# A change to a kernel

A Trainium2 kernel in raw Bass. Each change is traced through the code before it is run; then its result is given, and at the end why.

## The inputs

The reference program's inputs, by name, type and shape:

~~~text
x: float32 [16, 128, 128]
ctx_1024: float32 [16, 128, 128]
L0_xattn_Wq: float32 [128, 128]
L0_xattn_bq: float32 [128]
L0_xattn_Wk: float32 [128, 128]
L0_xattn_bk: float32 [128]
L0_xattn_Wv: float32 [128, 128]
L0_xattn_bv: float32 [128]
L0_xattn_Wo: float32 [128, 128]
L0_xattn_bo: float32 [128]
L0_ffn_Wqkv: float32 [6, 128, 3072]
L0_ffn_q_scale: float32 [6, 64]
L0_ffn_k_scale: float32 [6, 64]
L0_ffn_Wo: float32 [6, 1024, 128]
L0_ffn_ln_g: float32 [6, 128]
L0_ffn_ln_b: float32 [6, 128]
L0_ffn_W1: float32 [6, 128, 682]
L0_ffn_b1: float32 [6, 682]
L0_ffn_W2: float32 [6, 341, 128]
L0_ffn_b2: float32 [6, 128]
L1_xattn_Wq_c: float32 [128, 128]
L1_xattn_bq_c: float32 [128]
L1_xattn_Wk_s: float32 [128, 128]
L1_xattn_bk_s: float32 [128]
L1_xattn_Wv_s: float32 [128, 128]
L1_xattn_bv_s: float32 [128]
L1_xattn_Wq_s: float32 [128, 128]
L1_xattn_bq_s: float32 [128]
L1_xattn_Wk_c: float32 [128, 128]
L1_xattn_bk_c: float32 [128]
L1_xattn_Wv_c: float32 [128, 128]
L1_xattn_bv_c: float32 [128]
L1_xattn_Wg: float32 [128, 256]
L1_xattn_bg: float32 [128]
L1_ffn_wqkv: float32 [2, 128, 1536]
L1_ffn_q_scale: float32 [2, 64]
L1_ffn_k_scale: float32 [2, 64]
L1_ffn_wo: float32 [2, 512, 128]
L1_ffn_ln_g: float32 [2, 128]
L1_ffn_ln_b: float32 [2, 128]
L1_ffn_w1: float32 [2, 128, 682]
L1_ffn_b1: float32 [2, 682]
L1_ffn_w2: float32 [2, 341, 128]
L1_ffn_b2: float32 [2, 128]
~~~

## The kernel

This version passes the check below. Parts that the changes do not touch are left out, as marked.

~~~python
from contextlib import ExitStack
import numpy as np
import concourse.bass as bass
from concourse import mybir
ALU = mybir.AluOpType
ACT = mybir.ActivationFunctionType
F32 = mybir.dt.float32
I32 = mybir.dt.int32
BF16 = mybir.dt.bfloat16
AX = mybir.AxisListType
P = 128
NB = 16
# ... lines 13 to 24 left out
RSQ = 11
# ... lines 26 to 47 left out
def build(nc, A, out):
# ... lines 49 to 56 left out
    with ExitStack() as ctx:
        sb = lambda name, shape, dt=F32: ctx.enter_context(nc.sbuf_tensor(name, shape, dt))
# ... lines 59 to 121 left out
        ftok = quads(fcen)
# ... lines 123 to 132 left out
        fy = [sb(f"fy{i}", [P, 4]) for i in range(4)]
        f_st = sb("f_st", [P, 4, 6])
        f_mv = sb("f_mv", [P, 4, 2])
# ... lines 136 to 140 left out
        rstd = sb("rstd", [P, NB])
# ... lines 142 to 151 left out
        LN = {n: sem("ln_" + n) for n in "mean cen sq var bc xn".split()}
        ln_rsqrt = sem("ln_rsqrt")
        FF = {n: sem("ff_" + n) for n in "x in tok st mv rstd bc xn aff up ge gelu hid y z outer".split()}
# ... lines 155 to 166 left out
        PHASES = [dict(net=0, lo=0, hi=96, per_layer=16, layer0=0, depth=6, inner=1024, pre="L0_ffn_",
# ... lines 168 to 175 left out
        def nth(i, p):
            return p + 1 if i == 0 else p + 1 - PHASES[1]["lo"]
# ... lines 178 to 184 left out
        def ff_phase(ph, s):
            t = s - ph["lo"]
            first, steps, groups = (7, 4, 24) if ph["net"] == 0 else (5, 2, 8)
            if t < first:
                return -1, -1, -1
            g, c = divmod(t - first, steps)
            f = 4 * ph["layer0"] + g
            return c, f if g < groups else -1, f - 1 if 1 <= g <= groups else -1
# ... lines 193 to 204 left out
        def pe_broadcast(k, o):
            for j in range(4):
                b = 4 * k + j
                mm = nc.tensor.transpose(bank4[o][:, j, :], rstd[:, b:b + 1].to_broadcast([P, P]), ident[:])
# ... lines 209 to 213 left out
        def dve_centre(dve, m, k, o, src):
            b = slice(k * BLK, (k + 1) * BLK)
            dve.wait_ge(LN["mean"], m * 4 + (k + 1))
            nc.vector.tensor_tensor(cen[:, b], src[:, b], bank[o][:], ALU.subtract).then_inc(LN["cen"], 1)
        def rsqrt(dve, i, before, var_sem, T, o, b0, b1_, at_):
            c = slice(b0, b1_)
            if i == 0:
                dve.wait_ge(var_sem, before + 1)
# ... lines 222 to 224 left out
            dve.wait_ge(T, before * RSQ + i)
            if i == 1:
                ins = nc.vector.tensor_scalar(lt_y[0][:, c].bitcast(I32), lt_s[:, c].bitcast(I32), -0.5, MAGIC,
                                              ALU.mult, ALU.add)
            else:
                n, part = divmod(i - 2, 3)
                y = lt_y[n][:, c]
                if part == 0:
                    ins = nc.vector.scalar_tensor_tensor(out=lt_a[:, c], in0=y, scalar=-0.5, in1=y, op0=ALU.mult, op1=ALU.mult)
                elif part == 1:
                    ins = nc.vector.tensor_tensor(lt_b[:, c], lt_a[:, c], lt_s[:, c], ALU.mult)
                else:
                    dst = lt_y[n + 1] if n < 2 else rstd
                    ins = nc.vector.scalar_tensor_tensor(out=dst[:, c], in0=lt_b[:, c], scalar=1.5, in1=y,
                                                         op0=ALU.add, op1=ALU.mult)
            ins.then_inc(T, 1)
        def dve_normalise(dve, m, k, o, dst):
            b = slice(k * BLK, (k + 1) * BLK)
            dve.wait_ge(LN["bc"], m * 4 + (k + 1))
            nc.vector.tensor_tensor(dst[:, b], cen[:, b], bank[o][:], ALU.mult).then_inc(LN["xn"], 1)
# ... lines 245 to 253 left out
        def g_broadcast(pe, n, k, o):
            pe.wait_ge(ln_rsqrt, (n + 3) * RSQ)
# ... lines 256 to 259 left out
        def g_centre(dve, n, k, o):
            dve.wait_ge(LN["mean"], NBLK + n + 1)
            nc.vector.tensor_tensor(g_cen[n % 2], group(base_x, k), bank[o][:], ALU.subtract).then_inc(LN["cen"], 1)
        def g_newton(dve, n, k, o):
            for i in range(RSQ):
                rsqrt(dve, i, n + 2, LN["var"], ln_rsqrt, o, 4 * k, 4 * k + 4, 0)
        def g_normalise(dve, n, k, o):
            dve.wait_ge(LN["bc"], NBLK + n + 1)
            nc.vector.tensor_tensor(group(z, k), g_cen[n % 2], bank[o][:], ALU.mult).then_inc(LN["xn"], 1)
# ... lines 269 to 289 left out
        def x_subtract(dve, t, b):
            dve.wait_ge(X0["mx%d" % t], 2 * b + 1)
            at(dve, X0["pt%d" % t], b - 1)
            nc.vector.tensor_tensor(x_p[t][b % 2], bank4[t], x_mx[b % 2][:, 4 * t:4 * t + 4].unsqueeze(2).to_broadcast([P, 4, P]),
                                    ALU.subtract).then_inc(X0["mx%d" % t], 1)
        block = ctx.enter_context(nc.Block())
        @block.sync
        def _(sp):
# ... lines 298 to 320 left out
            def load_scales(ph, layer):
                for j, n in enumerate(("q_scale", "k_scale")):
                    sp.dma_start(qks[:, j, :], A[ph["pre"] + n][layer - ph["layer0"]].rearrange("(o d) -> o d", o=1).to_broadcast([P, DH])
# ... lines 324 to 350 left out
            def weights_part(layer, part):
                ph = PHASES[0] if layer < 6 else PHASES[1]
# ... lines 353 to 389 left out
            def shifted_batch(ph, p):
                for i in range(1 if ph["net"] == 0 else 2):
# ... lines 392 to 397 left out
                    else:
                        sp.wait_ge(LN["xn"], (1 if ph["net"] == 0 else 3) * NBLK + b // 4 + 1)
# ... lines 400 to 447 left out
            sp_phase(PHASES[0])
            next_weights(7)
            sp_phase(PHASES[1])
# ... lines 451 to 466 left out
        def _(pe):
# ... lines 468 to 480 left out
            def first_broadcast(k, o):
                pe.wait_ge(ln_rsqrt, RSQ * (1 if k == 0 else 2))
# ... lines 483 to 491 left out
            def x_queries(k, o):
                pe.wait_ge(LN["xn"], k + 1)
# ... lines 494 to 529 left out
            def x_step(s):
# ... lines 531 to 555 left out
                if s == 7:
                    pe.wait_ge(ln_rsqrt, 2 * RSQ + 1)
                if s == 8:
                    pe.wait_ge(LN["xn"], NBLK + 1)
# ... lines 560 to 568 left out
            def pe_phase(ph):
                lo, hi, inner, ni = ph["lo"], ph["hi"], ph["inner"], ph["net"]
                live = lambda p: lo <= p < hi
                def project_in(i, p, part, o, name):
                    w, off = layer_of(ph, p) % 2, part * inner + (512 * i if ni == 0 else 0)
                    src = hs[i if ni else 0][p % 4]
                    nc.tensor.matmul(bank[o][:], src[:], wqkv[w][:, off:off + 512], start=True, stop=True
                                     ).then_inc(AT[name] if part < 2 else AT[name][i], 1)
                def queries(i, p):
                    u = i if ni else 0
                    pe.wait_ge(AT["hs"][u][p % 2], 32 * ((p - lo * u) // 2 + 1))
                    project_in(i, p, 0, 0, "q")
                def keys(i, p):
                    u = i if ni else 0
# ... lines 583 to 659 left out
                def project_out(p, units, name):
# ... lines 661 to 666 left out
                    for k in range(n):
                        i, j = units[k // 4], k % 4
                        mm = nc.tensor.matmul(bank4[7][:, 0, :], wo[w][:, i, j, :] if ni == 0 else wo[w][:, j // 2, j % 2, :],
                                              o_t[i][:, j * P:(j + 1) * P], start=(k == 0), stop=(k == n - 1))
                    mm.then_inc(AT["y"][name], 1)
                def normal_free(s):
                    at(pe, nt, RSQ * min(s, hi))
# ... lines 674 to 680 left out
                def ff_channels(f, s):
                    normal_free(s)
                    at(pe, FF["z"], f)
                    pe.wait_ge(FF["xn"], 2 * f + 2)
                    for j in range(4):
                        mm = nc.tensor.transpose(bank4[2][:, j, :], ftok[:, j, :], ident[:])
# ... lines 687 to 724 left out
                def feed_forward_0(s, slot_):
                    if 1 <= s < 7:
                        group_norm(s, slot_)
                    c, f, before = ff_phase(ph, s)
                    if c == 0 and f >= 0 and slot_ == 0:
                        ff_tokens(f, s)
                    if c == 0 and before >= 0 and slot_ == 1:
                        ff_down(before, s)
                    if c == 1 and f >= 0 and slot_ == 0:
                        ff_channels(f, s)
                    if c == 1 and f >= 0 and slot_ > 0:
                        ff_gate(f, slot_ - 1, s)
                    if c == 2 and f >= 0 and slot_ == 0:
                        ff_gate(f, 2, s)
                    if c == 2 and f >= 0 and slot_ == 2:
                        ff_up(f, 0, s)
                    if c == 3 and f >= 0 and slot_ < 2:
                        ff_up(f, 1 + slot_, s)
# ... lines 743 to 752 left out
                def feed_forward_1(s, slot_):
                    if s - lo in (1, 3):
                        group_norm_1(s, slot_)
                    c, f, before = ff_phase(ph, s)
                    if c == 0 and f >= 0 and slot_ == 0:
                        ff_tokens(f, s)
                    if c == 0 and before >= 0 and slot_ == 1:
                        ff_down(before, s)
# ... lines 761 to 768 left out
                def step_0(s):
# ... lines 770 to 794 left out
                    feed_forward_0(s, 0)
# ... lines 796 to 820 left out
                    feed_forward_0(s, 1)
# ... lines 822 to 847 left out
                    feed_forward_0(s, 2)
# ... lines 849 to 870 left out
                def step_1(s):
# ... lines 872 to 965 left out
                return (step_0, feed_forward_0) if ni == 0 else (step_1, project_out)
            def y_first_projections(p):
                pe.wait_ge(LN["xn"], 2 * NBLK + p // 2 + 1)
# ... lines 969 to 972 left out
            def y_second_projections(p):
                pe.wait_ge(LN["xn"], 2 * NBLK + max(p // 2 + 1, 2))
# ... lines 975 to 1009 left out
            def y_gate(p):
                pe.wait_ge(YP["oe"], 2 * p + 2)
                at(pe, YP["ge"], p)
                if p == 0:
                    pe.wait_ge(LN["xn"], NBLK + 7)
# ... lines 1015 to 1040 left out
            def half_broadcast(h, o):
                pe.wait_ge(FF["rstd"], RSQ * (32 + h))
                for j in range(2):
                    mm = nc.tensor.transpose(bank4[o][:, j, :], fy[3][:, 2 * h + j:2 * h + j + 1].to_broadcast([P, P]), ident[:])
# ... lines 1045 to 1105 left out
            t0, ff0 = pe_phase(PHASES[0])
            t1, project_out = pe_phase(PHASES[1])
            def between(s, part):
                if (s, part) == (1, 1):
                    ff0(99, 0)
                    ff0(99, 1)
                if (s, part) == (1, 2):
                    ff0(99, 2)
                if (s, part) == (2, 1):
                    ff0(100, 0)
                    pe.wait_ge(FF["outer"], 3)
                    g_mean(pe, 6, 2, 6)
                if (s, part) == (2, 2):
                    g_var(pe, 6, 2, 6)
                    ff0(100, 1)
                if (s, part) == (3, 0):
                    g_broadcast(pe, 6, 2, 6)
                    ff0(100, 2)
                if (s, part) == (3, 1):
                    ff0(101, 0)
                if (s, part) == (4, 0):
                    ff0(101, 2)
                if s == 4 and part > 0:
                    ff0(102, part - 1)
                if (s, part) == (5, 0):
                    ff0(103, 1)
# ... lines 1132 to 1138 left out
                if s in (7, 9):
                    n = 8 + (s - 7) // 2
                    if part == 0:
                        pe.wait_ge(LN["xn"], NBLK + n)
# ... lines 1143 to 1189 left out
            pe.wait_ge(LN["xn"], 1)
# ... lines 1191 to 1196 left out
            pe.wait_ge(LN["xn"], 2)
            x_keys(2, 4)
            pe.wait_ge(LN["xn"], 3)
            x_values_in(2, 5)
            pe.wait_ge(LN["xn"], 4)
# ... lines 1202 to 1216 left out
            for s in range(98):
                t0(s)
            y_step(0)
            t0(98)
            for s in range(1, 10):
                y_step(s)
            t1(96)
            y_step(10)
            y_step(11)
            for s in range(97, 112 + 2):
                t1(s)
# ... lines 1228 to 1231 left out
        def _(act):
# ... lines 1233 to 1250 left out
            def masks():
                act.wait_ge(ld_c, 80)
                nc.scalar.activation(ident_b[:], ident[:], ACT.Copy).then_inc(XP["act"], 1)
                for n in range(2):
                    for a in range(2):
                        w = DH if n == 0 else P
                        o = 2 * DH * n + w * a
                        nc.scalar.activation(mask_b[n][:, a], mask_f[:, o:o + w].unsqueeze(1).to_broadcast([P, 4, w]), ACT.Copy
# ... lines 1259 to 1306 left out
            def act_phase(ph):
                lo, hi, ni = ph["lo"], ph["hi"], ph["net"]
# ... lines 1309 to 1350 left out
                def outputs(i, p):
                    act.wait_ge(AT["o"][i], p + 1)
                    if ni == 0:
# ... lines 1354 to 1356 left out
                    if ni == 0:
# ... lines 1358 to 1379 left out
                def step_0(s):
                    c, f, before = ff_phase(ph, s)
# ... lines 1382 to 1421 left out
                def step_1(s):
                    c, f, before = ff_phase(ph, s)
# ... lines 1424 to 1466 left out
                return (step_0, ff_tokens, ff_affine, ff_gelu) if ni == 0 else (step_1, outputs)
# ... lines 1468 to 1504 left out
            def half_affine(h):
                act.wait_ge(FF["xn"], 62 + h + 1)
# ... lines 1507 to 1538 left out
            t0, ff0_tokens, ff0_affine, ff0_gelu = act_phase(PHASES[0])
            t1, outputs = act_phase(PHASES[1])
# ... lines 1541 to 1572 left out
            for s in range(98):
                t0(s)
            y_step(0)
            t0(98)
            for s in range(1, 10):
                y_step(s)
            t1(96)
            y_step(10)
            y_step(11)
            for s in range(97, 112 + 2):
                t1(s)
                if s >= 112:
                    output(s - 112, s - 112)
            tail(outputs)
        @block.gpsimd
        def _(pool):
            nc.gpsimd.memset(mean_w[:], 1.0 / P).then_inc(c_pool, 1)
            for i in range(2):
                for j in range(4):
                    nc.gpsimd.memset(hs[i][j][:], 0.0).then_inc(c_pool, 1)
            nc.gpsimd.memset(fx[:], 0.0).then_inc(c_pool, 1)
            pool.wait_ge(ld_c, 80)
            def rotary_scales(layer):
                w, hd = layer % 2, DH // 2
                pool.wait_ge(ld_rot, 32 * (layer + 1))
                last = 96 + 8 * (layer - 7) if layer > 7 else 16 * (layer - 1)
                at(pool, AT["rq"], 2 * last)
                at(pool, AT["rk"], 2 * last)
                for c in range(2):
                    nc.gpsimd.tensor_tensor(rot[w][:, 2 * c, :], rot_c[0 if layer < 6 else 1][:, 2 * c, :], qks[:, c, :], ALU.mult)
                    for a in range(2):
                        ins = nc.gpsimd.tensor_tensor(rot[w][:, 2 * c + 1, a * hd:(a + 1) * hd],
                                                      rot_c[0 if layer < 6 else 1][:, 2 * c + 1, a * hd:(a + 1) * hd],
                                                      qks[:, c, (1 - a) * hd:(2 - a) * hd], ALU.mult)
                ins.then_inc(rot_done, 1)
            for s in range(NB + 1):
                if s >= 1:
                    b = s - 1
                    at(pool, X0["vs"], b - 1)
                    pool.wait_ge(XP["act"], V_READY[b // 4])
                    nc.gpsimd.tensor_tensor(x_vm[b % 2], batch(x_v, b).unsqueeze(1).to_broadcast([P, 4, P]), v_mask[:], ALU.mult
                                            ).then_inc(X0["vm"], 1)
                if s < NB:
                    at(pool, X0["s"], 2 * s - 2)
                    pool.wait_ge(XP["dve"], K_READY[s // 4])
                    nc.gpsimd.tensor_tensor(x_km[s % 2], batch(x_k, s).unsqueeze(1).to_broadcast([P, 4, P]),
                                            head_m[:].unsqueeze(2).to_broadcast([P, 4, P]), ALU.mult).then_inc(X0["km"], 1)
                if s == 4:
                    rotary_scales(0)
            def pool_phase(ph):
                lo, hi, ni = ph["lo"], ph["hi"], ph["net"]
                live = lambda p: lo <= p < hi
                def add(i, p, c):
                    pool.wait_ge(AT["rk" if c else "rq"], un(i, p))
                    t = rc[i][c][p % 2]
                    nc.gpsimd.tensor_tensor(t, t, rs[i][c], ALU.add).then_inc(AT["ak" if c else "aq"][i], 1)
                def normal(i, p, c):
                    pool.wait_ge(AT["ak" if c else "aq"][i], p + 1)
                    pool.wait_ge(nt, RSQ * (p + 1))
                    t = heads(rc[i][c][p % 2])
                    nc.gpsimd.tensor_tensor(t, t, rnorm[p % 2][:, i, HU * c:HU * c + HU].unsqueeze(2).to_broadcast([P, HU, DH]),
                                            ALU.mult).then_inc(AT["mk" if c else "mq"][i], 1)
                def divide_all(i, p):
                    pool.wait_ge(AG["ri"][i][0], p + 1)
# ... lines 1637 to 1649 stand in the diff
                    nc.gpsimd.tensor_tensor(t, t, ainv[p % 2][:, i, 4 * g:4 * g + 4].unsqueeze(2).to_broadcast([P, 4, P]),
                                            ALU.mult).then_inc(AG["dv"][i][g], 1)
                def step_0(s):
                    if live(s - 1):
                        add(1, s - 1, 0)
                        normal(0, s - 1, 0)
                        normal(1, s - 1, 1)
                        normal(1, s - 1, 0)
                        normal(0, s - 1, 1)
                    if live(s):
                        add(0, s, 0)
                    if live(s - 2):
                        divide_all(0, s - 2)
                    if live(s):
                        add(0, s, 1)
# ... lines 1665 to 1673 stand in the diff
                    if live(s - 1):
                        normal(0, s - 1, 0)
                        normal(0, s - 1, 1)
                    if live(s):
                        add(0, s, 1)
                    if live(s - 2):
                        divide(1, s - 2, 0)
                    if live(s - 1):
                        normal(1, s - 1, 1)
                    if live(s - 2):
                        divide(1, s - 2, 1)
                    if live(s - 1):
                        add(1, s - 1, 0)
                        normal(1, s - 1, 0)
                        divide(0, s - 1, 0)
# ... lines 1689 to 1696 stand in the diff
                o = y_o[p % 2]
                nc.gpsimd.tensor_tensor(y_d, o[:, 0:256], o[:, 256:512], ALU.subtract).then_inc(YP["di"], 1)
            def y_add(p):
                pool.wait_ge(YP["oe"], 2 * p + 1)
                x = base_x[:, 256 * p:256 * p + 256]
                nc.gpsimd.tensor_tensor(x, x, y_o[p % 2][:, 256:512], ALU.add).then_inc(YP["x1"], 1)
            def y_scale(p):
                pool.wait_ge(YP["sm"], 4 * p + 4)
                nc.gpsimd.tensor_tensor(y_p[p % 2], y_p[p % 2], y_inv[:].unsqueeze(2).to_broadcast([P, 4, P]), ALU.mult
                                        ).then_inc(YP["sc"], 1)
            def y_step(s):
                second, fourth = y_pair(s - 1), y_pair(s - 3)
                if fourth >= 0:
                    y_difference(fourth)
                    y_add(fourth)
                if second >= 0:
                    y_scale(second)
            for s in range(98):
                t0(s)
                if s % 16 == 12 and s // 16 < 6:
                    rotary_scales(s // 16 + 1)
# ... lines 1718 to 1725 stand in the diff
            for s in range(97, 112 + 2):
                t1(s)
        @block.vector
        def _(dve):
            def tokens(k):
                dve.wait_ge(io_ps, 2 * k + 1)
                nc.vector.tensor_copy(group(base_x, k), bank[2 * (k % 2)][:]).then_inc(io_dve, 1)
            def x_keys(k, n, o):
                dve.wait_ge(XP["p"], n)
                nc.vector.tensor_scalar(group(x_k, k), bank[o][:], xb[:, 1:2], None, ALU.add).then_inc(XP["dve"], 1)
            def first_newton(first, last, o):
                for i in range(RSQ):
                    rsqrt(dve, i, 0 if first == 0 else 1, LN["var"], ln_rsqrt, o, 4 * first, 4 * last, 0)
            def x_probs(t, b):
                dve.wait_ge(X0["pt%d" % t], b + 1)
                at(dve, X0["vs"], b)
                nc.vector.tensor_copy(x_pt[t], bank4[4 + t % 2]).then_inc(X0["pe%d" % t], 1)
            def x_sums(b):
                dve.wait_ge(X0["vs"], b + 1)
                at(dve, X0["n"], 2 * b)
                nc.vector.reciprocal(x_rec, bank4[6][:, 1, :]).then_inc(X0["n"], 1)
            def x_outputs(b):
                dve.wait_ge(X0["n"], 2 * b + 1)
                at(dve, X0["y"], b + 1)
                nc.vector.tensor_tensor(x_o, bank4[6][:, 0, :], x_rec, ALU.mult).then_inc(X0["n"], 1)
            def x_residual(b):
                dve.wait_ge(X0["y"], b + 2)
                if b == 0:
                    dve.wait_ge(XP["dve"], BO_READY)
                x = batch(base_x[:], b)
                nc.vector.scalar_tensor_tensor(out=x, in0=bank4[7][:, 0, :], scalar=xbo[:, 0:1], in1=x,
                                               op0=ALU.add, op1=ALU.add).then_inc(X0["res"], 1)
            def x_step(s):
                live = lambda b: 0 <= b < NB
                if live(s - 1):
                    x_row_max(dve, 1, s - 1)
                if live(s):
                    x_row_max(dve, 2, s)
                if s == 6:
                    g_centre(dve, 0, 0, 7)
                if s == 7:
                    g_newton(dve, 0, 0, 7)
                if s == 8:
                    g_normalise(dve, 0, 0, 7)
                if live(s - 1):
                    x_subtract(dve, 1, s - 1)
                if live(s):
                    x_row_max(dve, 3, s)
                if live(s - 2):
                    x_sums(s - 2)
                if live(s):
                    x_subtract(dve, 3, s)
                if live(s - 2):
                    x_outputs(s - 2)
                if live(s - 1):
# ... lines 1781 to 1788 left out
            def dve_phase(ph):
                lo, hi, ni = ph["lo"], ph["hi"], ph["net"]
                live = lambda p: lo <= p < hi
                def rotate(i, p, c):
# ... lines 1793 to 1799 left out
                    nc.vector.tensor_tensor(heads(rc[i][c][p % 2]), src,
                                            r[:, 2 * c, :].unsqueeze(1).to_broadcast([P, HU, DH]), ALU.mult)
                    hd = DH // 2
                    for a in range(2):
                        dst = heads(rs[i][c])[:, :, a * hd:(a + 1) * hd]
                        ins = nc.vector.tensor_tensor(dst, src[:, :, (1 - a) * hd:(2 - a) * hd],
                                                      r[:, 2 * c + 1, a * hd:(a + 1) * hd].unsqueeze(1).to_broadcast([P, HU, hd]),
                                                      ALU.mult)
# ... lines 1808 to 1822 left out
                def ff_done(s):
                    c, f, before = ff_phase(ph, s)
                    if f < 0 or c < 0:
                        at(dve, FF["z"], before + 1)
                    elif ni == 0 and c == 0:
                        dve.wait_ge(FF["rstd"], RSQ * (f + 1))
                    elif c == (3 if ni == 0 else 1):
                        dve.wait_ge(FF["hid"], 3 * f + 3)
                    elif ni == 0 and c == 2:
                        dve.wait_ge(FF["hid"], 3 * f + 1)
                    else:
                        dve.wait_ge(FF["ge"], 3 * f + (2 if ni == 0 else 1))
                n_s, n_b, n_c = (bank[2][:, 64 + 32 * k:96 + 32 * k].rearrange("p (i n) -> p i n", i=2) for k in range(3))
                def newton(p, first, last):
                    for k in range(first, last):
# ... lines 1838 to 1844 left out
                        else:
                            dve.wait_ge(nt, RSQ * p + k)
                            if k == 1:
                                ins = nc.vector.tensor_scalar(ny[0][:].bitcast(I32), n_s.bitcast(I32), -0.5, MAGIC, ALU.mult, ALU.add)
                            else:
                                n, part = divmod(k - 2, 3)
                                y = ny[n][:]
                                if part == 0:
                                    ins = nc.vector.tensor_tensor(n_b, y, n_s, ALU.mult)
                                elif part == 1:
                                    ins = nc.vector.scalar_tensor_tensor(out=n_c, in0=n_b, scalar=-0.5, in1=y,
                                                                         op0=ALU.mult, op1=ALU.mult)
                                else:
# ... lines 1858 to 1861 left out
                                    ins = nc.vector.scalar_tensor_tensor(out=ny[n + 1][:] if n < 2 else rnorm[p % 2][:], in0=n_c,
                                                                         scalar=1.5, in1=y, op0=ALU.add, op1=ALU.mult)
# ... lines 1864 to 1889 left out
                def ff_stats(f):
                    dve.wait_ge(FF["tok"], f + 1)
                    for j in range(4):
                        ins = nc.vector.bn_stats(f_st[:, j, :], ftok[:, j, :])
                    ins.then_inc(FF["st"], 1)
                    dve.wait_ge(FF["st"], f + 1)
                    for j in range(4):
                        ins = nc.vector.bn_aggr(f_mv[:, j, :], f_st[:, j, :])
                    ins.then_inc(FF["mv"], 1)
                f_s, f_b, f_c = (bank[2][:, 16 + 4 * k:20 + 4 * k] for k in range(3))
                def ff_newton(f):
                    T = FF["rstd"]
                    for k in range(RSQ):
                        if k == 0:
                            dve.wait_ge(FF["mv"], f + 1)
                            ins = nc.vector.tensor_scalar(f_s, f_mv[:, :, 1], EPS, None, ALU.add)
                        else:
                            dve.wait_ge(T, RSQ * f + k)
                            if k == 1:
                                ins = nc.vector.tensor_scalar(fy[0][:].bitcast(I32), f_s.bitcast(I32), -0.5, MAGIC, ALU.mult, ALU.add)
                            else:
                                n, part = divmod(k - 2, 3)
                                if part == 0:
                                    ins = nc.vector.tensor_tensor(f_b, fy[n][:], f_s, ALU.mult)
                                elif part == 1:
                                    ins = nc.vector.scalar_tensor_tensor(out=f_c, in0=f_b, scalar=-0.5, in1=fy[n][:],
                                                                         op0=ALU.mult, op1=ALU.mult)
                                else:
                                    ins = nc.vector.scalar_tensor_tensor(out=fy[n + 1][:], in0=f_c, scalar=1.5, in1=fy[n][:],
                                                                         op0=ALU.add, op1=ALU.mult)
                        ins.then_inc(T, 1)
                def ff_normalise(f):
                    dve.wait_ge(FF["rstd"], RSQ * (f + 1))
                    for j in range(4):
                        ins = nc.vector.tensor_scalar(ftok[:, j, :], ftok[:, j, :], f_mv[:, j, 0:1], fy[3][:, j:j + 1],
                                                      ALU.subtract, ALU.mult)
                    ins.then_inc(FF["xn"], 2)
                def ff_gate(f, c):
                    w = CH[c][1]
                    dve.wait_ge(FF["up"], 6 * f + c + 1)
                    nc.vector.tensor_copy(gl[c][0:w, :], bank[2][0:w, :]).then_inc(FF["ge"], 1)
                def ff_hidden(f, c):
                    w = CH[c][1]
                    dve.wait_ge(FF["up"], 6 * f + c + 4)
                    dve.wait_ge(FF["gelu"], 3 * f + c + 1)
                    nc.vector.scalar_tensor_tensor(out=hid[c][0:w, :], in0=bank[2][0:w, :], scalar=b1[f // 4 % 2][0:w, c:c + 1],
                                                   in1=gl[c][0:w, :], op0=ALU.add, op1=ALU.mult).then_inc(FF["hid"], 1)
                def ff_close(f):
                    b = slice((f % 4) * BLK, (f % 4 + 1) * BLK)
                    dve.wait_ge(FF["y"], f + 1)
                    nc.vector.scalar_tensor_tensor(out=z[:, b], in0=bank[2][:], scalar=lnp[f // 4 % 2][:, 2:3], in1=z[:, b],
                                                   op0=ALU.add, op1=ALU.add).then_inc(FF["z"], 1)
                def group_norm(s, slot_):
                    n = (s + 1) // 2
                    if s % 2 == 1 and slot_ == 0:
                        g_centre(dve, n, n, 2)
                    if s % 2 == 1 and slot_ == 2:
                        g_newton(dve, n, n, 2)
                    if s % 2 == 0 and slot_ == 0:
                        g_normalise(dve, n, n, 2)
                def feed_forward_0(s, slot_):
                    if 1 <= s < 7:
                        group_norm(s, slot_)
                    c, f, before = ff_phase(ph, s)
                    if c == 0 and before >= 0 and slot_ == 1:
                        ff_close(before)
# ... lines 1956 to 1962 stand in the diff
                    if c == 2 and f >= 0 and slot_ == 2:
                        ff_hidden(f, 0)
                    if c == 3 and f >= 0 and slot_ < 2:
                        ff_hidden(f, 1 + slot_)
                def group_norm_1(s, slot_):
                    n = 10 + (s - lo - 1) // 2
                    if slot_ == 0:
                        g_centre(dve, n, n - 8, 2)
                    if slot_ == 2:
                        g_newton(dve, n, n - 8, 2)
                    if slot_ == 3:
                        g_normalise(dve, n, n - 8, 2)
                def feed_forward_1(s, slot_):
                    if s - lo in (1, 3):
                        group_norm_1(s, slot_)
                    c, f, before = ff_phase(ph, s)
                    if c == 0 and before >= 0 and slot_ == 1:
                        ff_close(before)
                    if c == 0 and f >= 0 and slot_ == 2:
                        ff_stats(f)
                        ff_newton(f)
                    if c == 0 and f >= 0 and slot_ == 3:
                        ff_normalise(f)
                    if c == 0 and f >= 0 and slot_ == 4:
                        ff_gate(f, 0)
                    if c == 1 and f >= 0 and slot_ < 2:
                        ff_gate(f, 1 + slot_)
                    if c == 1 and f >= 0 and slot_ >= 2:
                        ff_hidden(f, slot_ - 2)
                def step_0(s):
                    if live(s - 1):
                        newton(s - 1, 9, 11)
                    if s == hi:
                        outer(ph, 0)
                        outer(ph, 1)
                    if live(s):
                        rotate(0, s, 1)
                        rotate(0, s, 0)
                    if s == 0:
                        x_step(NB + 1)
                    if live(s - 2):
                        row_sum_all(0, s - 2)
                    feed_forward_0(s, 0)
                    if live(s):
                        sum_squares(0, s, 1)
                        sum_squares(0, s, 0)
                    if live(s - 2):
                        row_max_all(1, s - 2)
                    if s < hi and (s - 7) % 4 == 2 and s >= 7:
                        outputs(s - 3)
                    if live(s):
                        rotate(1, s, 1)
                        rotate(1, s, 0)
                    if live(s - 3):
                        residual(0, s - 3)
                    feed_forward_0(s, 1)
                    if s == hi:
                        for k in range(2):
                            g_centre(dve, 4 + k, k, k)
                    if s == hi + 1:
                        for k in range(2):
                            g_normalise(dve, 4 + k, k, k)
                    if s < hi and (s - 7) % 4 == 2 and s >= 7:
                        turned(s - 1)
                    if live(s - 2):
                        row_sum_all(1, s - 2)
                    if live(s):
                        sum_squares(1, s, 0)
                        sum_squares(1, s, 1)
                    feed_forward_0(s, 2)
                    if live(s):
                        newton(s, 0, 3)
                    if live(s - 1):
                        row_max_all(0, s - 1)
# ... lines 2037 to 2042 stand in the diff
                def step_1(s):
                    if live(s - 2):
                        row_max(1, s - 2, 0)
                    if live(s - 1):
                        newton(s - 1, 6, 9)
                        newton(s - 1, 9, 11)
                    if live(s - 2):
                        row_max(1, s - 2, 1)
                    if live(s):
                        rotate(0, s, 0)
                    feed_forward_1(s, 0)
                    if live(s - 2):
                        row_sum(1, s - 2, 0)
                    if live(s):
                        rotate(0, s, 1)
                    if live(s - 2):
                        row_sum(1, s - 2, 1)
                    feed_forward_1(s, 1)
                    if live(s):
                        sum_squares(0, s, 0)
                        sum_squares(0, s, 1)
                    if live(s - 1):
                        row_max(0, s - 1, 1)
                    if live(s - 3):
                        residual(0, s - 3)
                    if live(s - 1):
                        row_max(0, s - 1, 0)
                    feed_forward_1(s, 2)
                    if live(s - 3):
                        residual(1, s - 3)
                    if live(s):
                        rotate(1, s, 0)
                    if live(s - 1):
                        row_sum(0, s - 1, 0)
                    feed_forward_1(s, 3)
                    if live(s):
                        rotate(1, s, 1)
                    if live(s - 1):
                        row_sum(0, s - 1, 1)
                    if live(s):
                        sum_squares(1, s, 0)
                    feed_forward_1(s, 4)
                    if live(s):
                        sum_squares(1, s, 1)
                        newton(s, 0, 3)
                        newton(s, 3, 6)
                return (step_0, feed_forward_0) if ni == 0 else (step_1, residual)
            def y_project(p, a):
                dve.wait_ge(YP["q2"], p + 1)
                at(dve, YP["s"], p)
                nc.vector.tensor_scalar(y_qk[1][:, 2 * a:2 * a + 2, :], bank4[1][:, 2 * a:2 * a + 2, :], yb[:, 2 + a:3 + a], None, ALU.add
                                        ).then_inc(YP["qk2"], 1)
            def y_row_max(p):
                dve.wait_ge(YP["s"], p + 1)
                at(dve, YP["sm"], 4 * p - 2)
                nc.vector.tensor_reduce(y_mx[:], bank4[3], AX.X, ALU.max).then_inc(YP["sm"], 1)
            def y_subtract(p):
                dve.wait_ge(YP["sm"], 4 * p + 1)
                at(dve, YP["pt"], p - 1)
                nc.vector.tensor_tensor(y_p[p % 2], bank4[3], y_mx[:].unsqueeze(2).to_broadcast([P, 4, P]), ALU.subtract
# ... lines 2103 to 2111 left out
            def y_gate(p, part):
# ... lines 2113 to 2119 left out
                elif part == 2:
                    dve.wait_ge(YP["di"], p + 1)
                    ins = nc.vector.tensor_tensor(y_m, y_e, y_d, ALU.mult)
# ... lines 2123 to 2130 left out
            nc.vector.tensor_scalar(xbq[:], xb[:, 0:1], float(1 / np.sqrt(XD)), None, ALU.mult).then_inc(XP["dve"], 1)
# ... lines 2132 to 2151 left out
            t0, ff0 = dve_phase(PHASES[0])
            t1, residual = dve_phase(PHASES[1])
            def half_centre(h, o):
                dve.wait_ge(FF["in"], 32 + h)
                nc.vector.tensor_tensor(half(fcen, h), half(fx_f, h), bank[o][:, 0:256], ALU.subtract).then_inc(FF["tok"], 1)
            def half_newton(h, o):
                T, c = FF["rstd"], slice(2 * h, 2 * h + 2)
                h_s, h_b, h_c = (bank[o][:, 16 + 4 * k:18 + 4 * k] for k in range(3))
                for k in range(RSQ):
# ... lines 2161 to 2164 left out
                    else:
                        dve.wait_ge(T, RSQ * (31 + h) + k)
                        if k == 1:
                            ins = nc.vector.tensor_scalar(fy[0][:, c].bitcast(I32), h_s.bitcast(I32), -0.5, MAGIC, ALU.mult, ALU.add)
                        else:
                            n, part = divmod(k - 2, 3)
                            y = fy[n][:, c]
                            if part == 0:
                                ins = nc.vector.tensor_tensor(h_b, y, h_s, ALU.mult)
                            elif part == 1:
                                ins = nc.vector.scalar_tensor_tensor(out=h_c, in0=h_b, scalar=-0.5, in1=y, op0=ALU.mult, op1=ALU.mult)
                            else:
                                ins = nc.vector.scalar_tensor_tensor(out=fy[n + 1][:, c], in0=h_c, scalar=1.5, in1=y,
                                                                     op0=ALU.add, op1=ALU.mult)
                    ins.then_inc(T, 1)
            def half_normalise(h, o):
                dve.wait_ge(FF["bc"], 32 + h)
                dve.wait_ge(FF["up"], 6 * 31)
                nc.vector.tensor_tensor(half(fxn, h), half(fcen, h), bank[o][:, 0:256], ALU.mult).then_inc(FF["xn"], 1)
            def half_hidden(h, c, o):
                w, f = CH[c][1], 31 + h
                dve.wait_ge(FF["up"], 6 * f + c + 4)
                dve.wait_ge(FF["gelu"], 3 * f + c + 1)
                dve.wait_ge(FF["y"], 31)
                nc.vector.scalar_tensor_tensor(out=half(hid[c], h)[0:w, :], in0=bank[o][0:w, 0:256], scalar=b1[1][0:w, c:c + 1],
                                               in1=half(gl[c], h)[0:w, :], op0=ALU.add, op1=ALU.mult).then_inc(FF["hid"], 1)
            def full_hidden(c, o):
                w = CH[c][1]
                dve.wait_ge(FF["up"], 6 * 30 + c + 4)
                dve.wait_ge(FF["gelu"], 3 * 30 + c + 1)
                nc.vector.scalar_tensor_tensor(out=hid[c][0:w, :], in0=bank[o][0:w, :], scalar=b1[1][0:w, c:c + 1],
                                               in1=gl[c][0:w, :], op0=ALU.add, op1=ALU.mult).then_inc(FF["hid"], 1)
            def full_close(o):
                dve.wait_ge(FF["y"], 31)
                x = group(z, 2)
                nc.vector.scalar_tensor_tensor(out=x, in0=bank[o][:], scalar=lnp[1][:, 2:3], in1=x, op0=ALU.add, op1=ALU.add
                                               ).then_inc(FF["z"], 1)
            def half_close(h, o):
                dve.wait_ge(FF["y"], 32 + h)
                x = half(group(z, 3), h)
                nc.vector.scalar_tensor_tensor(out=x, in0=bank[o][:, 0:256], scalar=lnp[1][:, 2:3], in1=x, op0=ALU.add, op1=ALU.add
                                               ).then_inc(FF["z"], 1)
            def half_outer(h):
                dve.wait_ge(FF["z"], 32 + h)
                x = half(group(base_x, 3), h)
                nc.vector.tensor_tensor(x, x, half(group(z, 3), h), ALU.add).then_inc(FF["outer"], 1)
            def tail(residual):
                residual(0, 111)
                half_centre(0, 1)
                residual(1, 111)
                for c, o in ((0, 5), (1, 6), (2, 2)):
                    full_hidden(c, o)
                half_newton(0, 1)
                half_centre(1, 7)
                half_normalise(0, 1)
                full_close(3)
                outer(PHASES[1], 2)
                half_newton(1, 7)
                for c, o in ((0, 5), (1, 6), (2, 2)):
                    half_hidden(0, c, o)
                half_normalise(1, 7)
                half_close(0, 1)
                half_outer(0)
                for c, o in ((0, 5), (1, 6), (2, 2)):
                    half_hidden(1, c, o)
                half_close(1, 3)
                half_outer(1)
            def between(s, part):
                if (s, part) == (1, 1):
                    ff0(99, 0)
                    ff0(99, 1)
# ... lines 2236 to 2241 stand in the diff
                if (s, part) == (2, 2):
                    g_newton(dve, 6, 2, 6)
                    ff0(100, 1)
                if (s, part) == (3, 0):
                    g_normalise(dve, 6, 2, 6)
                    ff0(100, 2)
                if (s, part) == (3, 1):
                    ff0(101, 0)
                if (s, part) == (4, 0):
                    ff0(101, 2)
                if s == 4 and part > 0:
                    ff0(102, part - 1)
                if (s, part) == (5, 0):
                    ff0(103, 1)
                    outer(PHASES[0], 3)
                if (s, part) == (5, 1):
                    g_centre(dve, 7, 3, 2)
                if (s, part) == (5, 2):
                    g_newton(dve, 7, 3, 2)
                if (s, part) == (6, 1):
                    g_normalise(dve, 7, 3, 2)
                if s in (7, 9):
                    n = 8 + (s - 7) // 2
                    if part == 0:
                        g_centre(dve, n, n - 8, 2)
                    if part == 1:
                        g_newton(dve, n, n - 8, 2)
                    if part == 2:
                        g_normalise(dve, n, n - 8, 2)
            def y_step(s):
                new, second, third, fourth = (y_pair(s - d) for d in range(4))
                between(s, 0)
                if second >= 0:
                    y_row_max(second)
                if new >= 0:
                    y_project(new, 0)
                if second >= 0:
                    y_subtract(second)
                if fourth >= 0:
                    y_gate(fourth, 0)
                between(s, 1)
                if new >= 0:
                    y_project(new, 1)
                if fourth >= 0:
                    y_gate(fourth, 1)
                if second >= 0:
                    y_row_sum(second)
                if fourth >= 0:
                    y_gate(fourth, 2)
                if second >= 0:
                    y_inverse(second)
                if fourth >= 0:
                    y_gate(fourth, 3)
                between(s, 2)
            for s in range(98):
                t0(s)
            y_step(0)
            t0(98)
            for s in range(1, 10):
                y_step(s)
            t1(96)
            y_step(10)
            y_step(11)
            for s in range(97, 112 + 2):
                t1(s)
                if s in (111, 113):
                    outer(PHASES[1], (s - 111) // 2)
# ... lines 2309 to 2326 left out
~~~

## The check

Each version is built for the chip and then run in the instruction-level simulator with its race detector on. The run must end, and the outputs must be finite and agree with the reference within bounds. A version can fail by a data race, a semaphore race, a deadlock, NaN or inf, wrong values, a read of memory that it has not written, or a refusal by the build. The simulator fills memory that was never written with NaN and refuses most reads of bytes that still belong to an earlier tile.

## Change 1, to the kernel above

~~~diff
--- before.py
+++ after.py
@@ -1637,13 +1637,6 @@
                     t = heads(pb[i][0][p % 2])
                     nc.gpsimd.tensor_tensor(t, t, ainv[p % 2][:, i, :].unsqueeze(2).to_broadcast([P, HU, DH]), ALU.mult
                                             ).then_inc(AG["dv"][i][0], 1)
-                def ff_normalise(f):
-                    pool.wait_ge(FF["rstd"], RSQ * (f + 1))
-                    nc.gpsimd.tensor_tensor(ftok, ftok, f_mv[:, :, 0].unsqueeze(2).to_broadcast([P, 4, P]), ALU.subtract
-                                            ).then_inc(FF["xn"], 1)
-                    pool.wait_ge(FF["xn"], 2 * f + 1)
-                    nc.gpsimd.tensor_tensor(ftok, ftok, fy[3][:].unsqueeze(2).to_broadcast([P, 4, P]), ALU.mult
-                                            ).then_inc(FF["xn"], 1)
                 def divide(i, p, g):
                     pool.wait_ge(AG["ri"][i][g], nth(g, p))
                     t = quads(pb[i][g][p % 2])
@@ -1665,9 +1658,6 @@
                         add(1, s, 1)
                     if live(s - 2):
                         divide_all(1, s - 2)
-                    c, f, before = ff_phase(ph, s)
-                    if c == 0 and f >= 0:
-                        ff_normalise(f)
                 def step_1(s):
                     if live(s - 2):
                         divide(0, s - 2, 1)
@@ -1689,8 +1679,8 @@
                     if live(s):
                         add(1, s, 1)
                         add(0, s, 0)
-                return step_0 if ni == 0 else step_1, ff_normalise
-            (t0, ff0_normalise), (t1, _) = pool_phase(PHASES[0]), pool_phase(PHASES[1])
+                return step_0 if ni == 0 else step_1
+            t0, t1 = pool_phase(PHASES[0]), pool_phase(PHASES[1])
             def y_difference(p):
                 pool.wait_ge(YP["oe"], 2 * p + 2)
                 at(pool, YP["gt"], 4 * p - 1)
@@ -1718,8 +1708,6 @@
             rotary_scales(7)
             for s in range(10):
                 y_step(s)
-                if s == 1:
-                    ff0_normalise(23)
             t1(96)
             y_step(10)
             y_step(11)
@@ -1956,7 +1944,9 @@
                     if c == 0 and f >= 0 and slot_ == 2:
                         ff_stats(f)
                         ff_newton(f)
-                    if c == 1 and f >= 0 and slot_ > 0:
+                    if c == 0 and f >= 0 and slot_ == 3:
+                        ff_normalise(f)
+                    if c == 1 and f >= 0 and slot_ in (1, 2):
                         ff_gate(f, slot_ - 1)
                     if c == 2 and f >= 0 and slot_ == 0:
                         ff_gate(f, 2)
@@ -2037,6 +2027,7 @@
                     if live(s):
                         newton(s, 3, 6)
                         newton(s, 6, 9)
+                    feed_forward_0(s, 3)
                     if s == hi:
                         for k in range(2):
                             g_newton(dve, 4 + k, k, k)
@@ -2236,6 +2227,7 @@
                     outer(PHASES[0], 2)
                 if (s, part) == (1, 2):
                     ff0(99, 2)
+                    ff0(99, 3)
                 if (s, part) == (2, 1):
                     ff0(100, 0)
                     g_centre(dve, 6, 2, 6)
~~~

### Trace

**Step 1. The hunks, in order.**
- H1: the GpSimd `ff_normalise` is removed: two in-place ops on `ftok` reading `f_mv` and `fy[3]`, waits on `FF["rstd"]` and `FF["xn"]`, two +1 on `FF["xn"]`.
- H2: its call at the end of the pool `step_0` (c == 0, f >= 0) is removed.
- H3: `pool_phase` returns only the step function.
- H4: the pool call `ff0_normalise(23)` after `y_step(1)` is removed.
- H5: the DVE `feed_forward_0` gains `ff_normalise(f)` at slot 3, and the gate condition becomes `slot_ in (1, 2)`.
- H6: the DVE `step_0` gains `feed_forward_0(s, 3)` after `newton(s, 6, 9)`.
- H7: the DVE `between` gains `ff0(99, 3)` after `ff0(99, 2)`.

**Step 2. Does every f still get one normalise?** For net 0, `ff_phase` has first 7, steps 4, groups 24, with f = g when g < 24. So c == 0 at s = 7, 11, ..., 99.
- s = 7 gives f = 0, s = 51 gives f = 11, s = 95 gives f = 22, s = 99 gives f = 23.
- The DVE runs `t0` for s = 0..98, so H6 covers f = 0..22, and H7 covers f = 23.
- The old pool loop ran s = 0..97 (f = 0..22) plus `ff0_normalise(23)`.

The two sets match, 24 each.

**Step 3. Does slot 3 fire anything else?**
- `group_norm(s, slot_)` tests only slots 0 and 2.
- `ff_close` needs slot 1.
- The c == 2 branches need slot 0 or 2, and the c == 3 branch needs `slot_ < 2`.
- The old `slot_ > 0` would have called `ff_gate(f, 2)` at s = 8, slot 3. `slot_ in (1, 2)` excludes it.
- For s < 7, `ff_phase` returns −1. For s = 96, 97, 98, c = 1, 2, 3, so slot 3 is empty.

Only the normalise is added.

**Step 4. The count on `FF["xn"]`.** The old path gave +1 twice per f. The new one ends in `ins.then_inc(FF["xn"], 2)`.
- The value after f is 2f + 2: 2 at f = 0, 24 at f = 11, 48 at f = 23.
- PE waits `pe.wait_ge(FF["xn"], 2 * f + 2)` and meets exactly these values.
- Phase 1 starts at layer0 = 6, so f = 24..30 brings the value to 62. This agrees with `act.wait_ge(FF["xn"], 62 + h + 1)`.
- Odd values below 48 are now skipped. The only printed waiter on them was the removed `pool.wait_ge(FF["xn"], 2 * f + 1)`.
- All printed increments now come from the DVE queue, which the Trainium skill (PSUM — Partial Sum Buffer) calls strict FIFO. Each wait has one increment that can meet it.

**Step 5. Are the new reads covered?** The operands are `ftok[:, j, :]`, `f_mv[:, j, 0:1]` and `fy[3][:, j:j + 1]`. They are `sb` tensors or a view of `fcen`, which GpSimd used before, so all are SBUF. The two scalars are fp32 [P, 1] of one dtype, which VectorE accepts.
- The Trainium skill (VectorE: DVE Perf Modes) warns that a same-engine read-after-write needs a semaphore.
- `fy[3]` is written at k = 10 of `ff_newton`: divmod(8, 3) = (2, 2), so the destination is `fy[n + 1]` = `fy[3]`. That increment brings `FF["rstd"]` to 11(f + 1).
- `dve.wait_ge(FF["rstd"], RSQ * (f + 1))` waits for 11, 132 and 264 at f = 0, 11 and 23.
- `f_mv` was complete at `dve.wait_ge(FF["mv"], f + 1)`, earlier on this queue.
- The writer of `ftok` is left out. It is awaited at `dve.wait_ge(FF["tok"], f + 1)`.
- The in-place write follows the `bn_stats` reads, awaited at `FF["st"]`.
- The four ops touch disjoint j slices. The result (x − mean) · rstd equals the old two steps.

Each read has a semaphore in front of it.

**Step 6. Are the later overwrites ordered after the normalise?** For f = 0:
- PE's `ff_channels(0)` waits xn ≥ 2 before it transposes `ftok`.
- The gate matmuls follow on PE, where matmuls complete in program order.
- DVE's `ff_gate(0, 0)` at s = 8 waits `FF["up"]` ≥ 1.
- `ff_stats(1)` and `ff_newton(1)` at s = 11 come later on the DVE, so their writes to `f_mv` and `fy[3]` follow the completed normalise.
- The refill of `ftok` sat behind PE's reads before and still does. The PE and ACT code is unchanged, and xn = 2f + 2 keeps its meaning.

The chain through xn orders these writes.

**Step 7. Neighbours on the DVE, and can the new wait hang?**
- At s = 7 the order is: `ff_newton(0)` in slot 2, `newton(7, 0, 3)`, `row_max_all(0, 6)`, `newton(7, 3..9)`, the normalise, then `newton(7, 9, 11)` at s = 8.
- `newton` uses `ny`, `rnorm` and `bank[2]` columns 64..159. The normalise touches none of these and no PSUM.
- Its only wait is met by an earlier DVE instruction.
- In `between`, `ff0(99, 2)` supplies 264 directly before it.

The normalise itself cannot block.

**Step 8. Does xn arriving later close a cycle?** PE needs xn ≥ 2 at s = 8, slot 0. The DVE must pass its work of step 7 up to slot 3 without needing PE beyond that point.
- The added prerequisites are `newton(7, 0..9)` and `row_max_all(0, 6)`.
- `ff_channels` begins with `normal_free(s)`, that is `at(pe, nt, RSQ * min(s, hi))` = 88 at s = 8. This needs `newton(7, 9, 11)`.
- That instruction group is later on the DVE than the normalise. PE therefore already depended on a later DVE point in the passing code.
- The same holds at s = 52 (572) and s = 96 (11 · 96 = 1056, `newton(95, 9, 11)` at the start of DVE step 96).
- For f = 23, nothing lies between `ff0(99, 2)` and `ff0(99, 3)`. PE's `ff0(100, 0)` at (2, 1) needed rstd = 264 through the pool before.

No new edge points backwards.

**Step 9. The waits lost on the pool queue.** The removed waits are `FF["rstd"]` ≥ 11(f + 1) and `FF["xn"]` ≥ 2f + 1. They also held later pool work behind DVE slot 2 of step s.
- They fired on one step in four only. `add`, `normal` and `divide_all` run on every step with their own waits (`rk`/`rq`, `ak`/`aq`, `nt`, `ri`). At s = 9, 10, 11 the preceding step held no such wait.
- The first op after the removed block, `add(1, 7, 0)` at s = 8, waits on `AT["rq"]`. `normal(0, 7, 0)` waits `nt` ≥ 88, a later DVE point than rstd = 11.
- `rotary_scales` runs at s = 12, 28, ..., which have c = 1. It carries `ld_rot`, `rq` and `rk` waits, and `normal` in the same step waits on a later `nt`.
- After H4, pool `y_step(2)` follows. `y_scale` waits `YP["sm"]`, and `y_add` and `y_difference` wait `YP["oe"]`.
- `y_add` writes `base_x` in columns 256p onward. `y_pair` and `outer` are left out. A `y_scale` wait at s = 2 lies in DVE step 1 before `between(1, 2)`, so some transitive cover is lost here. No printed line shows `y_add` relying on it, and its `oe` wait follows that pair's whole chain.

**Step 10. Weighing.** The set of f, the xn totals and the slot conditions agree. No memory is added. The riskiest new access is the same-engine read of `fy[3]` and `f_mv` as pointer scalars, closed by `dve.wait_ge(FF["rstd"], RSQ * (f + 1))`. The remaining doubt is a data race from the wait lost with `ff0_normalise(23)`, which no printed line supports. The version is expected to pass.

Verdict before the run: it passes the check (chance of passing: 90 in 100).

### Result

The version passed the check. It also gave the right result on a Trainium2 chip.

## Why change 1 passed

A near version deadlocked:

~~~text
DeadlockException: Deadlock detected!
simulate(): machine quiescent with 8 timeline(s) still parked — deadlock:
  Core 0: DVE waits for PE, PE waits for DVE.
  Core 0: DVE is stuck at I-40850 (TensorCopy, kernel.py:1918): ff_up (Sem132) is 2 and must be >= 3. PE I-5372 (Matmult, kernel.py:695) would add 1, but comes 1 instruction after I-5371, where PE is stuck; 195 more instructions would add to it.
  Core 0: PE is stuck at I-5371 (EventSemaphore, just before kernel.py:695): nt (Sem253) is 97 and must be >= 99. DVE I-40852 (TensorScalarPtr, kernel.py:1843) would add 1, but comes 1 instruction after I-40850, where DVE is stuck; 1134 more instructions would add to it.
[cut]
~~~

From that version to this one:

~~~diff
--- before.py
+++ after.py
@@ -1947,5 +1947,5 @@
                     if c == 0 and f >= 0 and slot_ == 3:
                         ff_normalise(f)
-                    if c == 1 and f >= 0 and slot_ > 0:
+                    if c == 1 and f >= 0 and slot_ in (1, 2):
                         ff_gate(f, slot_ - 1)
                     if c == 2 and f >= 0 and slot_ == 0:
~~~

The weak place was the new slot 3. `feed_forward_0(s, 3)` runs on every step of phase 0, so each open-ended slot test sees it. The old `slot_ > 0` was safe only because slots stopped at 2.

In the near version, step 8 (c = 1, f = 0) calls `ff_gate(0, 2)` at slot 3, which waits `FF["up"]` ≥ 6·0 + 2 + 1 = 3. The message shows DVE at I-40850 with ff_up at 2.

PE issues that gate only at `c == 2 ... slot_ == 0`, step 9. It is stuck at I-5371 on nt ≥ 99 = 11·9, likely `normal_free(9)`; the body of PE's `ff_gate` is left out. After `newton(8, 6, 9)`, nt is 88 + 9 = 97. The last two increments come from `newton(s - 1, 9, 11)` at the head of DVE step 9, starting with I-40852, queued behind the stuck copy.

The rule comes from the code and the message: a wait cannot be met when its increment depends on a later instruction of the waiting queue. `slot_ in (1, 2)` leaves gate 2 at step 9, after nt reaches 99.

The normalise waits only on `FF["rstd"]`, raised earlier on DVE, and `then_inc(FF["xn"], 2)` keeps the 2f + 2 that PE expects.

The trace in hindsight. Step 3 decided it: `slot_ in (1, 2)` excludes `ff_gate(f, 2)` at s = 8, slot 3, though the step did not follow that call to the cycle.

Step 9 is false in "A `y_scale` wait at s = 2 lies in DVE step 1 before `between(1, 2)`". Pool's pair there is `y_pair(1)`, which DVE handles as `second` in `y_step(2)`, after `between(1, 2)`.

The race-detector pass found no race from removing `ff0_normalise(23)`; the chip run gave the right result.

Steps resting on left-out lines include step 4 (layer0 = 6 for phase 1), step 5 (`fcen` in SBUF), step 6 (PE's gate body), step 7 (parts of `newton`), step 8 (`at`), step 9 (`y_pair`).

To carry over. When a new slot number is added to a step function that dispatches on the slot, run every open-ended slot test such as `slot_ > 0` with the new value. For each call it would fire, follow its wait to the producing engine and check that the producer does not need a later instruction of the waiting queue.
